# A change to a kernel

A Trainium2 kernel in Tile. Each change is traced through the code before it is run; then its result is given, and at the end why.

## The inputs

The reference program's inputs, by name, type and shape:

~~~text
L0_attn_x: float32 [4, 2048, 512]
L0_attn_ln_g: float32 [512]
L0_attn_ln_b: float32 [512]
L0_attn_W_qkv: float32 [512, 1536]
L0_attn_b_qkv: float32 [1536]
L0_attn_W_gate: float32 [512, 512]
L0_attn_b_gate: float32 [512]
L0_attn_W_proj: float32 [512, 512]
L0_attn_b_proj: float32 [512]
L0_ffn_U1: float32 [512, 128]
L0_ffn_V1: float32 [128, 2048]
L0_ffn_b1: float32 [2048]
L0_ffn_U2: float32 [2048, 128]
L0_ffn_V2: float32 [128, 512]
L0_ffn_b2: float32 [512]
~~~

## The kernel

This version passes the check below.

~~~python
from contextlib import ExitStack
import concourse.bass as bass
import concourse.tile as tile
from concourse import mybir
from concourse._compat import with_exitstack
from concourse.masks import make_identity, make_upper_triangular
F32 = mybir.dt.float32
I32 = mybir.dt.int32
AF = mybir.ActivationFunctionType
ALU = mybir.AluOpType
AX = mybir.AxisListType
P = 128
EPS = 1e-5
@with_exitstack
def tile_linear_attention_block(
    ctx: ExitStack,
    tc: tile.TileContext,
    x: bass.AP,
    ln_g: bass.AP,
    ln_b: bass.AP,
    w_qkv: bass.AP,
    b_qkv: bass.AP,
    w_gate: bass.AP,
    b_gate: bass.AP,
    w_proj: bass.AP,
    b_proj: bass.AP,
    u1: bass.AP,
    v1: bass.AP,
    b1: bass.AP,
    u2: bass.AP,
    v2: bass.AP,
    b2: bass.AP,
    out: bass.AP,
):
    nc = tc.nc
    B, T, D = x.shape
    DH = 32
    H = D // DH
    NK = D // P
    HG = P // DH
    FF = v1.shape[1]
    NF = FF // P
    R = u1.shape[1]
    NJ = 4
    NP = 2
    BT = NP * P
    NC = B * T // P
    SEQ = T // P
    assert D == 512 and R == P and T % (NJ * P) == 0
    xf = x.flatten_outer_dims()
    of = out.flatten_outer_dims()
    const = ctx.enter_context(tc.tile_pool(name="const", bufs=1))
    xp = ctx.enter_context(tc.tile_pool(name="xp", bufs=12))
    work = ctx.enter_context(tc.tile_pool(name="work", bufs=1))
    psum = ctx.enter_context(tc.tile_pool(name="psum", bufs=1, space=bass.MemoryType.PSUM))
    dram = ctx.enter_context(tc.tile_pool(name="dram", bufs=1, space=bass.MemoryType.DRAM))
    def bank(name):
        return psum.tile([P, 512], F32, tag="bank", bufs=6, name=name)
    x_of = {}
    def load_x(c):
        t = xp.tile([P, D], F32, tag="x", name=f"x_{c}")
        nc.sync.dma_start(t, xf[bass.ts(c, P), :])
        x_of[c] = t
    def columns(src, n, name, queue):
        t = const.tile([P, n], F32, tag=name, name=name)
        queue.dma_start(t, src.rearrange("(k p) -> p k", p=P))
        return t
    def weights(src, name):
        k, n = src.shape[0] // P, src.shape[1]
        t = const.tile([P, k, n], F32, tag=name, name=name)
        step = max(1, k // 4)
        pieces = []
        for c in range(0, k, step):
            pieces.append(
                lambda c=c: nc.sync.dma_start(
                    t[:, c : c + step, :],
                    src[c * P : (c + step) * P, :].rearrange("(k p) n -> p k n", p=P),
                )
            )
        return t, pieces
    def load(pieces):
        for piece in pieces:
            piece()
    def row(src, tag, bufs, name, queue):
        t = work.tile([1, D], F32, tag=tag, bufs=bufs, name=name)
        queue.dma_start(t, src.unsqueeze(0))
        return t
    load_x(0)
    bg_one = row(b_gate, "a", 4, "bg_one", nc.scalar)
    bp_one = row(b_proj, "oT", 1, "bp_one", nc.scalar)
    b2_one = row(b2, "back", 1, "b2_one", nc.scalar)
    b_col = columns(ln_b, NK, "b_col", nc.scalar)
    g_col = columns(ln_g, NK, "g_col", nc.scalar)
    B11, B21, B22, T4, T1, T2, T3 = range(7)
    B12 = T3
    NH = NK // 2
    wgv = const.tile([P, 7, NH, D], F32, tag="wgv", name="wgv")
    wqk = const.tile([P, 7, NH, D], F32, tag="wqk", name="wqk")
    def load_half(t, slot, src, half, col):
        for k in range(NH):
            at = (half * NH + k) * P
            nc.sync.dma_start(t[:, slot, k, :], src[at : at + P, col : col + D])
    load_half(wgv, B11, w_gate, 0, 0)
    load_half(wgv, B21, w_gate, 1, 0)
    for c in range(1, NJ):
        load_x(c)
    load_half(wgv, B12, w_qkv, 0, 2 * D)
    load_half(wgv, B22, w_qkv, 1, 2 * D)
    load_half(wqk, B11, w_qkv, 0, 0)
    load_half(wqk, B21, w_qkv, 1, 0)
    bqkv_one = [row(b_qkv[bass.ts(n, D)], "a", 4, f"bqkv_one_{n}", nc.sync) for n in range(3)]
    load_half(wqk, B12, w_qkv, 0, D)
    load_half(wqk, B22, w_qkv, 1, D)
    for c in range(NJ, 2 * NJ):
        load_x(c)
    wp = const.tile([P, NK, D], F32, tag="wp", name="wp")
    for g in range(NK):
        halves = w_proj[bass.ts(g, P), :].rearrange("(two p) n -> two p n", two=2)
        for half in range(2):
            at = (half ^ (g % 2)) * (P // 2)
            nc.sync.dma_start(wp[at : at + P // 2, g, :], halves[half])
    b1_col = columns(b1, NF, "b1_col", nc.sync)
    u1_sb, pieces = weights(u1, "u1_sb")
    load(pieces)
    v1_sb, pieces = weights(v1, "v1_sb")
    load(pieces)
    u2_sb, pieces = weights(u2, "u2_sb")
    load(pieces)
    v2_sb, pieces = weights(v2, "v2_sb")
    load(pieces)
    def rows(t, slots):
        return [t[:, slot, k, :] for slot in slots for k in range(NH)]
    rows_of = [rows(wqk, (B11, B21)), rows(wqk, (B12, B22)), rows(wgv, (B12, B22))]
    rows_gate = rows(wgv, (B11, B21))
    ident = const.tile([P, P], F32, tag="ident", name="ident")
    make_identity(nc, ident)
    causal = const.tile([P, P], F32, tag="causal", name="causal")
    make_upper_triangular(nc, causal, val=1.0, diag=True)
    keep = const.tile([P, NK, P + 1], F32, tag="keep", name="keep")
    nc.gpsimd.memset(keep, 1.0)
    nc.gpsimd.memset(keep[:, :, 0:1], 0.0)
    eps_col = const.tile([P, 1], F32, tag="eps_col", name="eps_col")
    nc.gpsimd.memset(eps_col, EPS)
    first_root = const.tile([P, 1], F32, tag="first_root", name="first_root")
    nc.scalar.activation(first_root, eps_col, AF.Sqrt)
    def new_moments(name):
        return work.tile([P, NJ, nc.vector.BN_AGGR_DIM], F32, tag="mv", bufs=5, name=name)
    def moments(src, mv, j):
        st = work.tile([P, nc.vector.BN_STATS_DIM], F32, tag="st", bufs=3, name="st")
        nc.vector.bn_stats(st, src)
        nc.vector.bn_aggr(mv[:, j, :], st)
    def inverse_root(v, tag, name):
        n = v.shape[-1]
        sd = work.tile([P, 2 * NJ], F32, tag="sd", bufs=2, name=f"sd_{name}")[:, 0:n]
        nc.scalar.activation(sd, v, AF.Sqrt)
        rs = work.tile([P, 2 * NJ], F32, tag=tag, bufs=5, name=f"{tag}_{name}")[:, 0:n]
        nc.vector.reciprocal(rs, sd)
        return rs
    def inverse_root_by_steps(v, tag, name):
        n = v.shape[-1]
        rs = work.tile([P, 2 * NJ], F32, tag=tag, bufs=5, name=f"{tag}_{name}")[:, 0:n]
        nc.gpsimd.tensor_scalar(
            rs.bitcast(I32), v.bitcast(I32), -0.5, float(0x5F3759DF), ALU.mult, ALU.add
        )
        t = work.tile([P, 2 * NJ], F32, tag="newton_t", name=f"newton_t_{name}")[:, 0:n]
        for _ in range(3):
            nc.gpsimd.tensor_mul(t, rs, rs)
            nc.gpsimd.tensor_mul(t, t, v)
            nc.gpsimd.tensor_scalar(t, t, -0.5, 1.5, ALU.mult, ALU.add)
            nc.gpsimd.tensor_mul(rs, rs, t)
        return rs
    def variances(n, name):
        return work.tile([P, 2 * NJ], F32, tag="newton_v", bufs=2, name=f"v_{name}")[:, 0:n]
    def normalizer(mean, rs, name, engine):
        n = rs.shape[-1]
        shift = work.tile([P, NJ], F32, tag="shift", bufs=6, name=f"shift_{name}")[:, 0:n]
        engine.tensor_mul(shift, mean, rs)
        engine.tensor_scalar_mul(shift, shift, -1.0)
        return rs, shift
    def normalized(src, norm, j, name):
        t = work.tile([P, D], F32, tag="xn", bufs=2, name=name)
        rs, shift = norm
        nc.scalar.activation(
            t, src, AF.Identity, scale=rs[:, j : j + 1], bias=shift[:, j : j + 1]
        )
        return t
    def features_first(src, name):
        ps = bank(name)
        for k in range(NK):
            nc.tensor.transpose(ps[:, bass.ts(k, P)], src[:, bass.ts(k, P)], ident)
        return ps.rearrange("p (g t) -> p g t", t=P)
    NQ = P // DH
    def blocks(src, name):
        st = work.tile([P, NQ, NK, DH], F32, tag="blocks", bufs=3, name=f"blocks_{name}")
        nc.vector.transpose(
            st.rearrange("p j k t -> p k j t"), src.rearrange("p (k j m) -> p k j m", k=NK, m=DH)
        )
        return st
    back = []
    def transfers_back():
        while back:
            back.pop(0)()
    def turned_in_quarters(src, to, name):
        st = blocks(src, name)
        dr = dram.tile([P, NQ, P], F32, tag="dr", bufs=6, name=f"dr_{name}")
        nc.sync.dma_start(dr, st.rearrange("p j k t -> p j (k t)"))
        transfers_back()
        def read():
            for i in range(NQ):
                nc.sync.dma_start(
                    to[:, i].rearrange("p k t -> p (k t)"),
                    dr[i * DH : (i + 1) * DH].rearrange("m j f -> j m f"),
                )
        back.append(read)
    features = []
    def features_back():
        while features:
            features.pop(0)()
    def turned(src, new_tile, name):
        st = blocks(src, name)
        dr = dram.tile([DH, NQ, NK, NQ, DH], F32, tag="drn", bufs=2, name=f"drn_{name}")
        for i in range(NQ):
            nc.sync.dma_start(
                dr[:, :, :, i, :].rearrange("m j k t -> m (j k) t"),
                st[i * DH : (i + 1) * DH].rearrange("m j k t -> m (j k) t"),
            )
        features.append(
            lambda: nc.sync.dma_start(
                new_tile().rearrange("p k t -> p (k t)"),
                dr.rearrange("m j k i t -> j m (k i t)"),
            )
        )
    first_norm = {}
    def first_norm_factors(chunks, mv):
        n = len(chunks)
        at = slice(chunks[0] % NJ, chunks[-1] % NJ + 1)
        name = str(chunks[0])
        inverse, engine = inverse_root_by_steps, nc.gpsimd
        if chunks[0] < 2 * NJ:
            inverse, engine = inverse_root, nc.vector
        v = variances(2 * n, name)
        engine.tensor_scalar_add(v[:, 0:n], mv[:, at, 1], EPS)
        engine.tensor_scalar(v[:, n:], mv[:, at, 1], 1.0 + EPS, EPS * EPS, ALU.mult, ALU.add)
        rs = inverse(v, "rs_o", name)
        norm = normalizer(mv[:, at, 0], rs[:, n:], f"o{name}", engine)
        back = work.tile([P, NJ], F32, tag="unscale", bufs=2, name=f"unscale_{name}")[:, 0:n]
        engine.tensor_mul(back, rs[:, 0:n], rs[:, n:])
        engine.tensor_mul(back, back, v[:, n:])
        for n, c in enumerate(chunks):
            first_norm[c] = norm, n, back[:, n : n + 1]
    xlT_of = {}
    def normalize_chunk(c):
        norm, n, _ = first_norm[c]
        xl = normalized(x_of[c], norm, n, f"xl_{c}")
        def new_tile():
            if c not in xlT_of:
                xlT_of[c] = work.tile([P, NK, P], F32, tag="xlT", bufs=2, name=f"xlT_{c}")
            return xlT_of[c]
        if c >= NJ + 2:
            return lambda: turned(xl, new_tile, f"xl_{c}")
        return lambda: nc.scalar.copy(new_tile(), features_first(xl, f"ps_xl_{c}"))
    def project(c, w, name):
        ps = bank(name)
        for k in range(NK):
            nc.tensor.matmul(
                ps, xlT_of[c][:, k, :], w[k], start=(k == 0), stop=(k == NK - 1)
            )
        return ps
    def temp(name):
        return work.tile([P, D], F32, tag="tmp", bufs=5, name=name)
    def gate_of(c):
        ps = project(c, rows_gate, f"ps_g_{c}")
        gate = new_gate(c)
        gate_input(c, gate, ps)
        return gate
    def new_gate(c):
        return work.tile([P, D], F32, tag="gate", bufs=2, name=f"gate_{c}")
    def gate_input(c, gate, product):
        nc.vector.scalar_tensor_tensor(gate, product, first_norm[c][2], bg_row, ALU.mult, ALU.add)
    def sigmoid_of(c, gate):
        total = work.tile([P, 1], F32, tag="total", bufs=NJ, name=f"total_{c}")
        nc.scalar.activation(gate, gate, AF.Sigmoid, accum_out=total)
        rg = work.tile([P, 1], F32, tag="rg", bufs=NJ, name=f"rg_{c}")
        return total, rg
    def gate_factor(total, rg):
        nc.vector.tensor_scalar(rg, total, 1.0 / D, EPS, ALU.mult, ALU.add)
        nc.vector.reciprocal(rg, rg)
    def combinations(c):
        a, b = xlT_of[c], xlT_of[c + 1]
        s = work.tile([P, 4, NH, P], F32, tag="combos", name=f"combos_{c}")
        lo, hi = slice(0, NH), slice(NH, NK)
        nc.gpsimd.tensor_add(s[:, 0], b[:, lo], b[:, hi])
        nc.gpsimd.tensor_sub(s[:, 1], s[:, 0], a[:, lo])
        nc.gpsimd.tensor_sub(s[:, 2], a[:, lo], b[:, lo])
        nc.gpsimd.tensor_sub(s[:, 3], a[:, hi], s[:, 1])
        return s
    def half_product(ps, stationary, w, slot, more=False):
        for k in range(NH):
            nc.tensor.matmul(
                ps,
                stationary[:, k, :],
                w[:, slot, k, :],
                start=(k == 0 and not more),
                stop=(k == NH - 1),
                skip_group_check=True,
            )
    def gates_and_values(c, s, meanwhile):
        a, b = xlT_of[c], xlT_of[c + 1]
        lo, hi = slice(0, NH), slice(NH, NK)
        ps1 = bank(f"ps_g_{c}")
        half_product(ps1, a[:, lo], wgv, B11)
        t1 = temp(f"g1_{c}")
        nc.scalar.copy(t1, ps1)
        ps2 = bank(f"ps_gu_{c}")
        half_product(ps2, s[:, 1], wgv, T2)
        u2 = temp(f"gu2_{c}")
        nc.vector.tensor_add(u2, ps2, t1)
        ps5 = bank(f"ps_g_{c + 1}")
        half_product(ps5, s[:, 2], wgv, T3)
        u3 = temp(f"gu3_{c}")
        nc.vector.tensor_add(u3, ps5, u2)
        meanwhile()
        half_product(ps1, a[:, hi], wgv, B21, more=True)
        g0 = new_gate(c)
        gate_input(c, g0, ps1)
        done = [sigmoid_of(c, g0)]
        half_product(ps5, b[:, hi], wgv, T4, more=True)
        g1 = new_gate(c + 1)
        nc.vector.tensor_add(g1, ps5, u2)
        gate_input(c + 1, g1, g1)
        done.append(sigmoid_of(c + 1, g1))
        loaded = work.tile([P, 1], F32, tag="loaded", name=f"loaded_{c}")
        nc.scalar.activation(loaded, eps_col, AF.Gelu_apprx_tanh)
        ps3 = bank(f"ps_gt_{c}")
        half_product(ps3, s[:, 0], wgv, T1)
        t5 = temp(f"g5_{c}")
        nc.vector.tensor_add(t5, ps3, bqkv_row[:, 2 * D : 3 * D])
        ps4 = bank(f"ps_v_{c}")
        half_product(ps4, s[:, 3], wgv, B22)
        v0, v1 = new_values(c), new_values(c + 1)
        nc.vector.tensor_add(v0, ps4, t5)
        nc.gpsimd.tensor_add(v1, u3, t5)
        nc.gpsimd.tensor_add(v0, v0, u2)
        for n, g in enumerate((g0, g1)):
            gate_factor(*done[n])
            gates[c + n] = g, done[n][1]
        values[c], values[c + 1] = v0, v1
    def queries_and_keys(c, s, first=None, factors=None, queries=None, later=None):
        a, b = xlT_of[c], xlT_of[c + 1]
        bq, bkq = bqkv_row[:, 0:D], bqkv_row[:, D : 2 * D]
        def half(ps, stationary, slot, more=False):
            half_product(ps, stationary, wqk, slot, more)
        def square(c, n, t):
            gate, rg = gates[c]
            nc.vector.scalar_tensor_tensor(t, t, 0.0, gate, ALU.max, ALU.mult)
            if n == 0:
                nc.scalar.activation(t, t, AF.Square, scale=rg)
                nc.scalar.activation(t, t, AF.Identity, bias=eps_col)
                return t
            sq = work.tile([P, D], F32, tag="k", bufs=3, name=f"k_{c}")
            nc.scalar.activation(sq, t, AF.Square, scale=rg)
            return sq
        ps1 = bank(f"ps_q_{c}")
        half(ps1, a[:, 0:NH], B11)
        t1 = temp(f"t1_{c}")
        nc.vector.tensor_add(t1, ps1, bq)
        if first:
            first()
        ps2 = bank(f"ps_u2_{c}")
        half(ps2, s[:, 1], T2)
        u2 = temp(f"u2_{c}")
        nc.vector.tensor_add(u2, ps2, t1)
        half(ps1, a[:, NH:NK], B21, more=True)
        if factors:
            factors()
        nc.vector.tensor_add(t1, ps1, bq)
        q0 = square(c, 0, t1)
        if queries:
            queries()
        ps3 = bank(f"ps_t5_{c}")
        half(ps3, s[:, 0], T1)
        t5 = temp(f"t5_{c}")
        nc.vector.tensor_add(t5, ps3, bkq)
        u4 = temp(f"u4_{c}")
        nc.gpsimd.tensor_add(u4, u2, t5)
        qT0 = turn_queries(c, q0)
        ps5 = bank(f"ps_q_{c + 1}")
        half(ps5, s[:, 2], T3)
        u3 = temp(f"u3_{c}")
        nc.vector.tensor_add(u3, ps5, u2)
        if later:
            later()
        ps4 = bank(f"ps_k_{c}")
        half(ps4, s[:, 3], B22)
        nc.vector.tensor_add(u4, ps4, u4)
        k0 = square(c, 1, u4)
        nc.gpsimd.tensor_add(u3, u3, t5)
        half(ps5, b[:, NH:NK], T4, more=True)
        kq0 = turn_keys(c, k0)
        nc.vector.tensor_add(u2, ps5, u2)
        q1 = square(c + 1, 0, u2)
        k1 = square(c + 1, 1, u3)
        transfers_back()
        def second():
            qT1 = turn_queries(c + 1, q1)
            kq1 = turn_keys(c + 1, k1)
            pairs[c + 1] = k1, qT1, kq1
        pairs[c] = k0, qT0, kq0
        return second
    def values_of(c):
        ps = project(c, rows_of[2], f"ps_v_{c}")
        values[c] = v = new_values(c)
        nc.vector.tensor_add(v, ps, bqkv_row[:, 2 * D : 3 * D])
    def new_values(c):
        return work.tile([P, D], F32, tag="v", bufs=3, name=f"v_{c}")
    state = {"S": None, "sums": None, "bank": None}
    def turn_queries(c, q):
        qT = work.tile([P, NQ, NK, DH], F32, tag="qT", bufs=3, name=f"qT_{c}")
        turned_in_quarters(q, qT, f"q_{c}")
        return qT
    def turn_keys(c, k):
        t = work.tile([P, NQ, NK, DH], F32, tag="kq", bufs=2, name=f"kq_{c}")
        turned_in_quarters(k, t, f"k_{c}")
        nc.gpsimd.tensor_scalar_add(k, k, EPS)
        return t
    def new_keys(c):
        kT = work.tile([P, NK, P + 1], F32, tag="kT", bufs=2, name=f"kT_{c}")
        if c % SEQ == 0:
            nc.gpsimd.memset(kT[:, :, 0:1], 0.0)
        else:
            nc.gpsimd.tensor_copy(kT[:, :, 0:1], state["sums"][:, :, P : P + 1])
        return kT
    def keys_of(kT, kq):
        nc.scalar.activation(
            kT[:, :, 1 : P + 1].rearrange("p k (i t) -> p k i t", t=DH),
            kq.rearrange("p i k t -> p k i t"),
            AF.Identity,
            bias=eps_col,
        )
    def sums_of(c, kT, qT):
        sums = work.tile([P, NK, P + 1], F32, tag="sums", name=f"sums_{c}")
        flat = "p g t -> p (g t)"
        nc.vector.tensor_tensor_scan(
            sums.rearrange(flat),
            keep.rearrange(flat),
            kT.rearrange(flat),
            0.0,
            ALU.mult,
            ALU.add,
        )
        state["sums"] = sums
        qs = work.tile([P, NK, P], F32, tag="qsum", name=f"qsum_{c}")
        nc.gpsimd.tensor_mul(
            qs.rearrange("p k (i t) -> p k i t", t=DH),
            qT.rearrange("p i k t -> p k i t"),
            sums[:, :, 1 : P + 1].rearrange("p k (i t) -> p k i t", t=DH),
        )
        return qs
    def scores_of(c, qT, kT):
        ps = [bank(f"ps_a_{c}_{r}") for r in range(HG)]
        for g in range(NK):
            for r in range(HG):
                rows = slice(r * DH, (r + 1) * DH)
                nc.tensor.matmul(
                    ps[r][:, bass.ts(g, P)],
                    kT[rows, g, 1 : P + 1],
                    qT[rows, :, g, :],
                    start=True,
                    stop=True,
                )
        scores = []
        for r in range(HG):
            a = work.tile([P, NK, P], F32, tag="a", bufs=4, name=f"a_{c}_{r}")
            nc.vector.tensor_tensor(
                a,
                ps[r].rearrange("p (g t) -> p g t", t=P),
                causal.unsqueeze(1).to_broadcast([P, NK, P]),
                ALU.mult,
            )
            scores.append(a)
        return scores
    def inverse_denominators(c, qs):
        back = work.tile([P, NK, P], F32, tag="back", name=f"back_{c}")
        nc.vector.transpose(back.rearrange("p g t -> p (g t)"), qs.rearrange("p g t -> p (g t)"))
        den = work.tile([P, H], F32, tag="den", bufs=2, name=f"den_{c}")
        nc.vector.reduce_sum(den, back.rearrange("p g (r d) -> p (g r) d", d=DH), axis=AX.X)
        nc.vector.tensor_scalar_add(den, den, EPS)
        inverse = work.tile([P, H], F32, tag="inverse", bufs=2, name=f"inverse_{c}")
        one, other = (
            t.rearrange("p (two odd i) -> p two odd i", two=2, odd=2) for t in (den, inverse)
        )
        nc.vector.reciprocal(other[:, :, 0], one[:, :, 0])
        lo, hi = slice(0, P // 2), slice(P // 2, P)
        nc.vector.reciprocal(other[lo, :, 1], one[hi, :, 1])
        nc.vector.reciprocal(other[hi, :, 1], one[lo, :, 1])
        den = inverse
        inv = work.tile([P, NK, P], F32, tag="back", name=f"inv_{c}")
        nc.vector.transpose(
            inv.rearrange("p g t -> p (g t)"), den.unsqueeze(2).to_broadcast([P, H, DH])
        )
        return inv
    def numerators_over(c, num, inv):
        oT = work.tile([P, NK, P], F32, tag="oT", name=f"oT_{c}")
        for odd in range(2):
            by_parity = "p (two odd) t -> p two odd t"
            nc.vector.tensor_tensor(
                oT.rearrange(by_parity, odd=2)[:, :, odd],
                num[odd][:, 0 : 2 * P].rearrange("p (two t) -> p two t", t=P),
                inv.rearrange(by_parity, odd=2)[:, :, odd],
                ALU.mult,
            )
        return oT
    def weighted(c, scores, qT, k, v, inv):
        S = state["S"]
        first = c % SEQ == 0
        num = [bank(f"ps_n_{c}"), bank(f"ps_m_{c}")]
        def place(g, r):
            at = r ^ (g % 2 * 2)
            return num[g % 2][at * DH : (at + 1) * DH, bass.ts(g // 2, P)]
        if not first:
            for g in range(NK):
                for r in range(HG):
                    rows = slice(r * DH, (r + 1) * DH)
                    nc.tensor.matmul(
                        place(g, r),
                        S[rows, g, :],
                        qT[rows, :, g, :],
                        start=(g < 2),
                        stop=False,
                        skip_group_check=True,
                    )
        for g in range(NK):
            for r in range(HG):
                h = g * HG + r
                nc.tensor.matmul(
                    place(g, r),
                    v[:, h * DH : (h + 1) * DH],
                    scores[r][:, g, :],
                    start=first and g < 2,
                    stop=True,
                    skip_group_check=True,
                )
        if inv is None:
            return num
        oT = numerators_over(c, num, inv)
        if c % SEQ != SEQ - 1:
            if first:
                state["bank"] = psum.tile([P, 512], F32, tag="S", name=f"ps_S_{c}")
            for g in range(NK):
                for r in range(HG):
                    h = slice((g * HG + r) * DH, (g * HG + r + 1) * DH)
                    nc.tensor.matmul(
                        state["bank"][r * DH : (r + 1) * DH, bass.ts(g, DH)],
                        k[:, h],
                        v[:, h],
                        start=first and g == 0,
                        stop=True,
                        skip_group_check=True,
                    )
            new = work.tile([P, NK, DH], F32, tag="S", bufs=2, name=f"S_{c}")
            nc.vector.tensor_copy(
                new, state["bank"][:, 0 : NK * DH].rearrange("p (g e) -> p g e", e=DH)
            )
            state["S"] = new
        return oT
    def project_out(c, oT, mv):
        ps = bank(f"ps_p_{c}")
        for g in range(NK):
            nc.tensor.matmul(ps, oT[:, g, :], wp[:, g, :], start=(g == 0), stop=(g == NK - 1))
        xt = x_of[c]
        nc.vector.tensor_add(xt, ps, xt)
        moments(xt, mv, c % NJ)
    x2T_of = {}
    def second_norm(chunks, mv):
        at = slice(chunks[0] % NJ, chunks[-1] % NJ + 1)
        name = str(chunks[0])
        v = variances(len(chunks), f"f{name}")
        nc.gpsimd.tensor_scalar_add(v, mv[:, at, 1], EPS)
        rs = inverse_root_by_steps(v, "rs_f", name)
        norm = normalizer(mv[:, at, 0], rs, f"f{name}", nc.gpsimd)
        def normalize(n, c):
            b, j = divmod(c, NP)
            if b not in x2T_of:
                x2T_of[b] = work.tile([P, NP, NQ, NK, DH], F32, tag="x2T", name=f"x2T_{b}")
            xt = x_of[c]
            x2 = normalized(xt, norm, n, f"x2_{c}")
            nc.gpsimd.tensor_add(xt, xt, b2_row)
            to = x2T_of[b][:, j]
            if c < NC - 1:
                turned_in_quarters(x2, to, f"x2_{c}")
                return None
            return lambda: nc.scalar.copy(
                to.rearrange("p i k t -> p k i t"),
                features_first(x2, f"ps_x2_{c}").rearrange("p k (i t) -> p k i t", t=DH),
            )
        return [lambda n=n, c=c: normalize(n, c) for n, c in enumerate(chunks)]
    def feed_forward(b):
        x2T = x2T_of.pop(b)
        held = {"h": {}}
        def down():
            ps = bank(f"ps_P_{b}")[:, 0:BT]
            for k in range(NK):
                nc.tensor.matmul(
                    ps,
                    u1_sb[:, k, :],
                    x2T[:, :, :, k, :].rearrange("p j i t -> p (j i) t"),
                    start=(k == 0),
                    stop=(k == NK - 1),
                )
            if b < NC // NP - 1:
                held["p"] = work.tile([P, BT], F32, tag="pT", name=f"pT_{b}")
            else:
                held["p"] = temp(f"pT_{b}")[:, 0:BT]
            nc.vector.tensor_copy(held["p"], ps)
        def hidden(f):
            ps = bank(f"ps_h_{b}_{f}")[:, 0:BT]
            nc.tensor.matmul(ps, v1_sb[:, 0, bass.ts(f, P)], held["p"], start=True, stop=True)
            h = work.tile([P, BT], F32, tag="h", bufs=3, name=f"h_{b}_{f}")
            nc.scalar.activation(h, ps, AF.Gelu_apprx_tanh, bias=b1_col[:, f : f + 1])
            held["h"][f] = h
        def gather(f):
            nc.tensor.matmul(
                held["q"], u2_sb[:, f, :], held["h"].pop(f), start=(f == 0), stop=(f == NF - 1)
            )
        def both(f):
            if f < NF:
                hidden(f)
            if f == 2:
                held["q"] = psum.tile([P, 512], F32, tag="acc", name=f"ps_Q_{b}")[:, 0:BT]
            if f >= 2:
                gather(f - 2)
            if f == NF + 1:
                held["qs"] = work.tile([P, BT], F32, tag="pT", name=f"qs_{b}")
                nc.vector.tensor_copy(held["qs"], held["q"])
        def up(j):
            c = b * NP + j
            ps = bank(f"ps_u_{c}")
            nc.tensor.matmul(ps, held["qs"][:, bass.ts(j, P)], v2_sb[:, 0, :], start=True, stop=True)
            xt = x_of.pop(c)
            nc.vector.tensor_add(xt, ps, xt)
            nc.sync.dma_start(of[bass.ts(c, P), :], xt)
        return (
            [down]
            + [lambda f=f: both(f) for f in range(NF + 2)]
            + [lambda j=j: up(j) for j in range(NP)]
        )
    rest = []
    def pump(n):
        for _ in range(min(n, len(rest))):
            rest.pop(0)()
    ones = keep[:, 0, 1 : P + 1]
    bg_row = const.tile([P, D], F32, tag="bg_row", name="bg_row")
    bqkv_row = const.tile([P, 3 * D], F32, tag="bqkv_row", name="bqkv_row")
    bp_row = const.tile([P, D], F32, tag="bp_row", name="bp_row")
    b2_row = const.tile([P, D], F32, tag="b2_row", name="b2_row")
    def spread(to, one, name):
        ps = bank(name)
        nc.tensor.matmul(ps, ones[0:1, :], one, start=True, stop=True)
        return lambda: nc.scalar.copy(to, ps)
    offsets = {}
    def offset_terms(n):
        t = offsets[n] = temp(f"offset_{n}")
        nc.vector.tensor_scalar_mul(t, rows_of[n][0], b_col[:, 0:1])
        for k in range(1, NK):
            nc.vector.scalar_tensor_tensor(
                t, rows_of[n][k], b_col[:, k : k + 1], t, ALU.mult, ALU.add
            )
        nc.vector.tensor_add(t[0:1, :], t[0:1, :], bqkv_one[n])
    def gain_in_weights(n, engine):
        for k in range(NK):
            w, gain = rows_of[n][k], g_col[:, k : k + 1]
            if engine is nc.scalar:
                engine.activation(w, w, AF.Copy, scale=gain)
            else:
                engine.tensor_scalar_mul(w, w, gain)
    def offset_sum(n):
        cols = slice(n * D, (n + 1) * D)
        ps = bank(f"ps_b_{n}")
        nc.tensor.matmul(ps, ones, offsets.pop(n), start=True, stop=True)
        if n == 1:
            nc.vector.tensor_sub(bqkv_row[:, cols], ps, bqkv_row[:, 0:D])
        else:
            nc.scalar.copy(bqkv_row[:, cols], ps)
    ctx.enter_context(tc.manual_schedule())
    mv_first = mv_second = None
    gates, values = {}, {}
    pairs = {}
    keys = {}
    combos = {}
    waiting = []
    def combine(c):
        combos[c] = combinations(c)
    def first_moments(n):
        nonlocal mv_first
        if n >= NC:
            return
        if n % NJ == 0:
            mv_first = new_moments(f"mv_{n // NJ}")
        moments(x_of[n], mv_first, n % NJ)
        if n % NJ == NJ - 1:
            first_norm_factors(range(n + 1 - NJ, n + 1), mv_first)
    def new_keys_in_step(c):
        kT = new_keys(c)
        keys_of(kT, pairs[c][2])
        keys[c] = kT, None
    def sums_and_products(c):
        if c not in keys:
            new_keys_in_step(c)
        kT = keys[c][0]
        keys[c] = kT, sums_of(c, kT, pairs[c][1])
    def scores_in_step(e):
        return scores_of(e, pairs[e][1], keys[e][0])
    def denominators_in_step(e):
        nc.gpsimd.tensor_add(x_of[e], x_of[e], bp_row)
        return inverse_denominators(e, keys[e][1])
    def rest_of_attention(e, scores, inv):
        return weighted(e, scores, pairs[e][1], pairs[e][0], values.pop(e), inv)
    def project_in_step(e, oT):
        nonlocal mv_second
        if e % NJ == 0:
            mv_second = new_moments(f"mv2_{e // NJ}")
        project_out(e, oT, mv_second)
    def nothing():
        pass
    def normalize_pair(c):
        if c < NC:
            return [normalize_chunk(n) for n in (c, c + 1)]
        return []
    def difference(w, to, engine):
        one, other = {T1: (B12, B11), T2: (B22, T1), T3: (B22, B12), T4: (B21, T2)}[to]
        engine.tensor_sub(w[:, to], w[:, one], w[:, other])
    early = work.tile([P, NP, NQ, NK, DH], F32, tag="x2T", name="xlT_early")
    for j in range(NP):
        xlT_of[2 + j] = early[:, j].rearrange("p i k t -> p (i k t)").rearrange(
            "p (k t) -> p k t", t=P
        )
    def sigmoids(chunks, inputs):
        done = [sigmoid_of(c, gate) for c, gate in zip(chunks, inputs)]
        for c, gate, (total, rg) in zip(chunks, inputs, done):
            gates[c] = gate, rg
        def factors():
            for total, rg in done:
                gate_factor(total, rg)
        return factors
    mv = new_moments("mv_0")
    moments(x_of[0], mv, 0)
    first_norm_factors([0], mv)
    spread(bg_row, bg_one, "ps_bg")()
    spread(bp_row, bp_one, "ps_bp")()
    b2_spread = spread(b2_row, b2_one, "ps_b2")
    normalize_chunk(0)()
    for c in range(1, NJ):
        moments(x_of[c], mv, c)
    first_norm_factors(range(1, NJ), mv)
    turn_xl = normalize_chunk(1)
    offset_terms(2)
    g0 = gate_of(0)
    turn_xl()
    offset_terms(0)
    turn_xl = [normalize_chunk(c) for c in (2, 3)]
    g1 = gate_of(1)
    b2_spread()
    gain_in_weights(2, nc.scalar)
    for turn in turn_xl:
        turn()
    offset_sum(2)
    gain_in_weights(0, nc.scalar)
    combine(0)
    offset_terms(1)
    gain_in_weights(1, nc.vector)
    difference(wqk, T1, nc.vector)
    difference(wqk, T2, nc.vector)
    values_of(0)
    offset_sum(0)
    values_of(1)
    difference(wqk, T3, nc.gpsimd)
    difference(wqk, T4, nc.gpsimd)
    offset_sum(1)
    sigmoids((0, 1), (g0, g1))()
    def moments_meanwhile():
        first_moments(NJ)
        first_moments(NJ + 1)
    second = queries_and_keys(0, combos.pop(0), later=moments_meanwhile)
    combine(2)
    second()
    transfers_back()
    g2 = gate_of(2)
    first_moments(NJ + 2)
    first_moments(NJ + 3)
    turn_xl = normalize_pair(NJ)
    g3 = gate_of(3)
    kT = new_keys(0)
    keys_of(kT, pairs[0][2])
    keys[0] = kT, None
    factors = sigmoids((2, 3), (g2, g3))
    values_of(2)
    for n in (8, 9):
        load_x(n)
    held = {}
    def sums_of_first():
        sums_and_products(0)
    def scores_of_first():
        held["scores"] = scores_in_step(0)
    second = queries_and_keys(
        2,
        combos.pop(2),
        sums_of_first,
        factors,
        scores_of_first,
        lambda: new_keys_in_step(1),
    )
    inv = denominators_in_step(0)
    oT = rest_of_attention(0, held["scores"], inv)
    for turn in turn_xl:
        turn()
    sums_and_products(1)
    scores = scores_in_step(1)
    combine(NJ)
    new_keys_in_step(2)
    values_of(3)
    project_in_step(0, oT)
    inv = denominators_in_step(1)
    for to in (T1, T2, T4, T3):
        difference(wgv, to, nc.gpsimd)
    oT = rest_of_attention(1, scores, inv)
    sums_and_products(2)
    scores = scores_in_step(2)
    second()
    transfers_back()
    project_in_step(1, oT)
    inv = denominators_in_step(2)
    waiting += second_norm([0, 1], mv_second)
    oT = rest_of_attention(2, scores, inv)
    for c in range(NJ, NC, 2):
        e = c - 1
        for n in (c + 6, c + 7):
            if n < NC:
                load_x(n)
        held = {}
        def denominators():
            held["inv"] = denominators_in_step(e)
        later = c == NJ
        if later:
            gates_and_values(c, combos[c], lambda: new_keys_in_step(e))
            sums_and_products(e)
            while waiting:
                waiting.pop(0)()
            transfers_back()
            project_in_step(2, oT)
            turn_xl = normalize_pair(c + 2)
        else:
            gates_and_values(c, combos[c], denominators)
        scores = scores_in_step(e)
        def turn_features():
            for turn in turn_xl:
                turn()
        second = queries_and_keys(c, combos.pop(c), later=turn_features if later else None)
        rest += feed_forward((c - 4) // NP)
        pump(1)
        if later:
            denominators()
        oT = rest_of_attention(e, scores, held["inv"])
        features_back()
        second()
        for n in range(c + 4 if later else c + 6, c + 8):
            first_moments(n)
        pump(4)
        project_in_step(e, oT)
        transfers_back()
        pump(2)
        sums_and_products(c)
        waiting += second_norm([e - 1, e], mv_second)
        pump(2)
        scores = scores_in_step(c)
        inv = denominators_in_step(c)
        pump(4)
        while waiting:
            waiting.pop(0)()
        transfers_back()
        oT = rest_of_attention(c, scores, inv)
        if c + 2 < NC:
            combine(c + 2)
        pump(6)
        project_in_step(c, oT)
        if c + 2 < NC:
            pump(len(rest))
            sums_and_products(c + 1)
        for turn in normalize_pair(c + 4):
            turn()
    e = NC - 1
    new_keys_in_step(e)
    scores = scores_in_step(e)
    pump(len(rest))
    sums_and_products(e)
    num = rest_of_attention(e, scores, None)
    waiting += second_norm([e - 1], mv_second)
    rest += feed_forward(NC // NP - 2)
    pump(1)
    inv = denominators_in_step(e)
    pump(3)
    oT = numerators_over(e, num, inv)
    waiting.pop(0)()
    transfers_back()
    pump(2)
    project_in_step(e, oT)
    norm = second_norm([e], mv_second)
    pump(7)
    turn = norm[0]()
    pump(5)
    turn()
    pump(len(rest) - NP)
    last = feed_forward(NC // NP - 1)
    last.pop(0)()
    pump(len(rest))
    rest += last
    pump(len(rest))
_INS = [
    "L0_attn_x",
    "L0_attn_ln_g",
    "L0_attn_ln_b",
    "L0_attn_W_qkv",
    "L0_attn_b_qkv",
    "L0_attn_W_gate",
    "L0_attn_b_gate",
    "L0_attn_W_proj",
    "L0_attn_b_proj",
    "L0_ffn_U1",
    "L0_ffn_V1",
    "L0_ffn_b1",
    "L0_ffn_U2",
    "L0_ffn_V2",
    "L0_ffn_b2",
]
_OUTS = [((4, 2048, 512), "float32")]
def kernel(**inputs):
    import numpy as _np
    import concourse.bacc as _bacc
    import concourse.tile as _tile
    from concourse import mybir as _mybir
    from concourse.bass_utils import run_bass_kernel_spmd as _run
    nc = _bacc.Bacc("TRN2", target_bir_lowering=False, num_devices=1)
    arrays, args = {}, []
    for name in _INS:
        a = _np.ascontiguousarray(inputs[name])
        arrays[f"in_{name}_dram"] = a
        args.append(
            nc.dram_tensor(
                f"in_{name}_dram", a.shape, _mybir.dt.from_np(a.dtype), kind="ExternalInput"
            ).ap()
        )
    for i, (shape, dtype) in enumerate(_OUTS):
        dt = _mybir.dt.from_np(_np.dtype(dtype))
        args.append(nc.dram_tensor(f"out_{i}_dram", shape, dt, kind="ExternalOutput").ap())
    with _tile.TileContext(nc) as tc:
        tile_linear_attention_block(tc, *args)
    r = _run(nc, [arrays], core_ids=[0])
    got = tuple(r.results[0][f"out_{i}_dram"] for i in range(len(_OUTS)))
    return got[0]
~~~

## The check

Each version is built for the chip and then run in the instruction-level simulator with its race detector on. The run must end, and the outputs must be finite and agree with the reference within bounds. A version can fail by a data race, a semaphore race, a deadlock, NaN or inf, wrong values, a read of memory that it has not written, or a refusal by the build. The simulator fills memory that was never written with NaN and refuses most reads of bytes that still belong to an earlier tile. Tile gives a tile its slot at its first write; tiles of one tag take their slots in the order in which the code first writes them, while other ready work may be reordered; a deadlock over slots is found when the kernel is built.

## Change 1, to the kernel above

~~~diff
--- before.py
+++ after.py
@@ -50,7 +50,7 @@
     xf = x.flatten_outer_dims()
     of = out.flatten_outer_dims()
     const = ctx.enter_context(tc.tile_pool(name="const", bufs=1))
-    xp = ctx.enter_context(tc.tile_pool(name="xp", bufs=12))
+    xp = ctx.enter_context(tc.tile_pool(name="xp", bufs=10))
     work = ctx.enter_context(tc.tile_pool(name="work", bufs=1))
     psum = ctx.enter_context(tc.tile_pool(name="psum", bufs=1, space=bass.MemoryType.PSUM))
     dram = ctx.enter_context(tc.tile_pool(name="dram", bufs=1, space=bass.MemoryType.DRAM))
@@ -87,7 +87,7 @@
         return t
     load_x(0)
     bg_one = row(b_gate, "a", 4, "bg_one", nc.scalar)
-    bp_one = row(b_proj, "oT", 1, "bp_one", nc.scalar)
+    bp_one = row(b_proj, "oT", 2, "bp_one", nc.scalar)
     b2_one = row(b2, "back", 1, "b2_one", nc.scalar)
     b_col = columns(ln_b, NK, "b_col", nc.scalar)
     g_col = columns(ln_g, NK, "g_col", nc.scalar)
@@ -113,12 +113,15 @@
     load_half(wqk, B22, w_qkv, 1, D)
     for c in range(NJ, 2 * NJ):
         load_x(c)
-    wp = const.tile([P, NK, D], F32, tag="wp", name="wp")
+    wp = const.tile([P, 7, NH, D // 2], F32, tag="wp", name="wp")
     for g in range(NK):
         halves = w_proj[bass.ts(g, P), :].rearrange("(two p) n -> two p n", two=2)
         for half in range(2):
             at = (half ^ (g % 2)) * (P // 2)
-            nc.sync.dma_start(wp[at : at + P // 2, g, :], halves[half])
+            for col, slot in enumerate(((B11, B12), (B21, B22))[g // NH]):
+                nc.sync.dma_start(
+                    wp[at : at + P // 2, slot, g % NH, :], halves[half][:, bass.ts(col, D // 2)]
+                )
     b1_col = columns(b1, NF, "b1_col", nc.sync)
     u1_sb, pieces = weights(u1, "u1_sb")
     load(pieces)
@@ -178,7 +181,7 @@
         engine.tensor_scalar_mul(shift, shift, -1.0)
         return rs, shift
     def normalized(src, norm, j, name):
-        t = work.tile([P, D], F32, tag="xn", bufs=2, name=name)
+        t = temp(name)
         rs, shift = norm
         nc.scalar.activation(
             t, src, AF.Identity, scale=rs[:, j : j + 1], bias=shift[:, j : j + 1]
@@ -500,7 +503,7 @@
         )
         return inv
     def numerators_over(c, num, inv):
-        oT = work.tile([P, NK, P], F32, tag="oT", name=f"oT_{c}")
+        oT = work.tile([P, NK, P], F32, tag="oT", bufs=2, name=f"oT_{c}")
         for odd in range(2):
             by_parity = "p (two odd) t -> p two odd t"
             nc.vector.tensor_tensor(
@@ -565,11 +568,58 @@
         return oT
     def project_out(c, oT, mv):
         ps = bank(f"ps_p_{c}")
-        for g in range(NK):
-            nc.tensor.matmul(ps, oT[:, g, :], wp[:, g, :], start=(g == 0), stop=(g == NK - 1))
+        for col, slots in enumerate(((B11, B21), (B12, B22))):
+            for g in range(NK):
+                nc.tensor.matmul(
+                    ps[:, bass.ts(col, D // 2)],
+                    oT[:, g, :],
+                    wp[:, slots[g // NH], g % NH, :],
+                    start=(g == 0),
+                    stop=(g == NK - 1),
+                    skip_group_check=True,
+                )
         xt = x_of[c]
         nc.vector.tensor_add(xt, ps, xt)
         moments(xt, mv, c % NJ)
+    def output_combinations(early, late, name):
+        s = work.tile([P, 4, NH, P], F32, tag="combos", name=f"outs_{name}")
+        lo, hi = slice(0, NH), slice(NH, NK)
+        nc.gpsimd.tensor_add(s[:, 0], early[:, lo], early[:, hi])
+        nc.gpsimd.tensor_sub(s[:, 1], s[:, 0], late[:, lo])
+        nc.gpsimd.tensor_sub(s[:, 2], late[:, lo], early[:, lo])
+        nc.gpsimd.tensor_sub(s[:, 3], late[:, hi], s[:, 1])
+        return s
+    def project_two_out(c, early, late, s, mv):
+        lo, hi = slice(0, NH), slice(NH, NK)
+        left, right = slice(0, D // 2), slice(D // 2, D)
+        xe, xl = x_of[c], x_of[c + 1]
+        sums = temp(f"p_{c}")
+        u2, u3 = sums[:, left], sums[:, right]
+        t1 = temp(f"p1_{c}")[:, left]
+        def half_bank(name):
+            return bank(f"ps_{name}_{c}")[:, left]
+        ps5 = half_bank("pt")
+        half_product(ps5, s[:, 0], wp, T1)
+        nc.vector.tensor_add(xe[:, right], ps5, xe[:, right])
+        ps1 = half_bank("p")
+        half_product(ps1, late[:, lo], wp, B11)
+        nc.scalar.copy(t1, ps1)
+        ps6 = half_bank("pu")
+        half_product(ps6, s[:, 1], wp, T2)
+        nc.vector.tensor_add(u2, ps6, t1)
+        half_product(ps1, late[:, hi], wp, B21, more=True)
+        nc.vector.tensor_add(xl[:, left], ps1, xl[:, left])
+        ps7 = half_bank("pv")
+        half_product(ps7, s[:, 2], wp, T3)
+        nc.vector.tensor_add(u3, ps7, u2)
+        half_product(ps5, s[:, 3], wp, B22, more=True)
+        nc.vector.tensor_add(xl[:, right], xl[:, right], u2)
+        nc.vector.tensor_add(xl[:, right], ps5, xl[:, right])
+        half_product(ps7, early[:, hi], wp, T4, more=True)
+        moments(xl, mv, (c + 1) % NJ)
+        nc.vector.tensor_add(xe, xe, sums)
+        nc.vector.tensor_add(xe[:, left], ps7, xe[:, left])
+        moments(xe, mv, c % NJ)
     x2T_of = {}
     def second_norm(chunks, mv):
         at = slice(chunks[0] % NJ, chunks[-1] % NJ + 1)
@@ -586,7 +636,7 @@
             x2 = normalized(xt, norm, n, f"x2_{c}")
             nc.gpsimd.tensor_add(xt, xt, b2_row)
             to = x2T_of[b][:, j]
-            if c < NC - 1:
+            if c < NC - 2:
                 turned_in_quarters(x2, to, f"x2_{c}")
                 return None
             return lambda: nc.scalar.copy(
@@ -687,6 +737,7 @@
     pairs = {}
     keys = {}
     combos = {}
+    results = {}
     waiting = []
     def combine(c):
         combos[c] = combinations(c)
@@ -697,8 +748,8 @@
         if n % NJ == 0:
             mv_first = new_moments(f"mv_{n // NJ}")
         moments(x_of[n], mv_first, n % NJ)
-        if n % NJ == NJ - 1:
-            first_norm_factors(range(n + 1 - NJ, n + 1), mv_first)
+        if n == 2 * NJ - 1:
+            first_norm_factors(range(NJ, 2 * NJ), mv_first)
     def new_keys_in_step(c):
         kT = new_keys(c)
         keys_of(kT, pairs[c][2])
@@ -714,14 +765,21 @@
         nc.gpsimd.tensor_add(x_of[e], x_of[e], bp_row)
         return inverse_denominators(e, keys[e][1])
     def rest_of_attention(e, scores, inv):
-        return weighted(e, scores, pairs[e][1], pairs[e][0], values.pop(e), inv)
-    def project_in_step(e, oT):
+        results[e] = weighted(e, scores, pairs[e][1], pairs[e][0], values.pop(e), inv)
+    def project_in_step(e):
         nonlocal mv_second
         if e % NJ == 0:
             mv_second = new_moments(f"mv2_{e // NJ}")
-        project_out(e, oT, mv_second)
-    def nothing():
-        pass
+        project_out(e, results.pop(e), mv_second)
+    def combine_results(e):
+        combos["out"] = output_combinations(results[e - 1], results[e], e - 1)
+    def project_two_in_step(e):
+        nonlocal mv_second
+        if (e - 1) % NJ == 0:
+            mv_second = new_moments(f"mv2_{e // NJ}")
+        project_two_out(
+            e - 1, results.pop(e - 1), results.pop(e), combos.pop("out"), mv_second
+        )
     def normalize_pair(c):
         if c < NC:
             return [normalize_chunk(n) for n in (c, c + 1)]
@@ -794,46 +852,48 @@
     keys[0] = kT, None
     factors = sigmoids((2, 3), (g2, g3))
     values_of(2)
-    for n in (8, 9):
-        load_x(n)
     held = {}
     def sums_of_first():
         sums_and_products(0)
     def scores_of_first():
         held["scores"] = scores_in_step(0)
+    def features_and_keys():
+        for turn in turn_xl:
+            turn()
+        new_keys_in_step(1)
     second = queries_and_keys(
         2,
         combos.pop(2),
         sums_of_first,
         factors,
         scores_of_first,
-        lambda: new_keys_in_step(1),
+        features_and_keys,
     )
     inv = denominators_in_step(0)
-    oT = rest_of_attention(0, held["scores"], inv)
-    for turn in turn_xl:
-        turn()
+    rest_of_attention(0, held["scores"], inv)
     sums_and_products(1)
     scores = scores_in_step(1)
     combine(NJ)
     new_keys_in_step(2)
+    inv = denominators_in_step(1)
     values_of(3)
-    project_in_step(0, oT)
-    inv = denominators_in_step(1)
+    project_in_step(0)
     for to in (T1, T2, T4, T3):
         difference(wgv, to, nc.gpsimd)
-    oT = rest_of_attention(1, scores, inv)
+    rest_of_attention(1, scores, inv)
     sums_and_products(2)
     scores = scores_in_step(2)
     second()
     transfers_back()
-    project_in_step(1, oT)
+    project_in_step(1)
+    for to in (T1, T2, T4, T3):
+        difference(wp, to, nc.gpsimd)
     inv = denominators_in_step(2)
     waiting += second_norm([0, 1], mv_second)
-    oT = rest_of_attention(2, scores, inv)
+    rest_of_attention(2, scores, inv)
     for c in range(NJ, NC, 2):
         e = c - 1
-        for n in (c + 6, c + 7):
+        for n in (c + 4, c + 5):
             if n < NC:
                 load_x(n)
         held = {}
@@ -846,7 +906,6 @@
             while waiting:
                 waiting.pop(0)()
             transfers_back()
-            project_in_step(2, oT)
             turn_xl = normalize_pair(c + 2)
         else:
             gates_and_values(c, combos[c], denominators)
@@ -859,17 +918,20 @@
         pump(1)
         if later:
             denominators()
-        oT = rest_of_attention(e, scores, held["inv"])
+        rest_of_attention(e, scores, held["inv"])
+        combine_results(e)
         features_back()
         second()
-        for n in range(c + 4 if later else c + 6, c + 8):
+        for n in (c + 4, c + 5):
             first_moments(n)
         pump(4)
-        project_in_step(e, oT)
+        project_two_in_step(e)
         transfers_back()
         pump(2)
         sums_and_products(c)
         waiting += second_norm([e - 1, e], mv_second)
+        if c + 4 < NC:
+            first_norm_factors([c + 4, c + 5], mv_first)
         pump(2)
         scores = scores_in_step(c)
         inv = denominators_in_step(c)
@@ -877,11 +939,10 @@
         while waiting:
             waiting.pop(0)()
         transfers_back()
-        oT = rest_of_attention(c, scores, inv)
         if c + 2 < NC:
             combine(c + 2)
-        pump(6)
-        project_in_step(c, oT)
+        pump(len(rest) - NP)
+        rest_of_attention(c, scores, inv)
         if c + 2 < NC:
             pump(len(rest))
             sums_and_products(c + 1)
@@ -892,22 +953,21 @@
     scores = scores_in_step(e)
     pump(len(rest))
     sums_and_products(e)
-    num = rest_of_attention(e, scores, None)
-    waiting += second_norm([e - 1], mv_second)
+    rest_of_attention(e, scores, None)
     rest += feed_forward(NC // NP - 2)
     pump(1)
     inv = denominators_in_step(e)
     pump(3)
-    oT = numerators_over(e, num, inv)
-    waiting.pop(0)()
-    transfers_back()
+    results[e] = numerators_over(e, results[e], inv)
+    combine_results(e)
     pump(2)
-    project_in_step(e, oT)
-    norm = second_norm([e], mv_second)
-    pump(7)
-    turn = norm[0]()
-    pump(5)
-    turn()
+    project_two_in_step(e)
+    turn_x2 = second_norm([e - 1, e], mv_second)
+    pump(8)
+    turn_x2 = [turn() for turn in turn_x2]
+    pump(4)
+    for turn in turn_x2:
+        turn()
     pump(len(rest) - NP)
     last = feed_forward(NC // NP - 1)
     last.pop(0)()
~~~

### Trace

1. Hunks in order.
 - `xp` goes from 12 to 10 slots.
 - `oT`/`bp_one` get 2 slots.
 - `wp` becomes `[P, 7, NH, 256]`, loaded by 16 half-row DMAs.
 - `normalized` moves from tag "xn" (2 slots) to tag "tmp" (5 slots, shared).
 - `project_out` writes two column halves of one bank.
 - `output_combinations` (tag "combos") and `project_two_out` are new.
 - Chunk 62 of x2 is turned on the PE.
 - `first_norm_factors` runs per pair from chunk 8.
 - `results` carries oT.
 - `turn_xl` for chunks 4, 5 moves into the `later` hook of `queries_and_keys(2)`.
 - `difference(wp, ...)` is new. The loop and tail are reordered.

2. Space per partition: wp grows from 8192 to 7·2·256·4 = 14336 bytes (+6144) and oT by 2048. xp shrinks by 2·2048 = 4096 and xn by 4096. The net is 0 bytes.

3. x slots: 0..7 take eight, and c=4 loads 8, 9 (ten). c=6 loads 10, 11, which need x_0, x_1. `up` pops those in `pump(len(rest))` at the end of c=4. Each later trip repeats this.

4. wp contents: rows g=0,1 go to B11 (left) and B12 (right), g=2,3 to B21 and B22. The half swap `half ^ (g % 2)` is kept. `project_out` reads `slots[g // NH], g % NH`, matching. `difference` overwrites slot 6 (B12, also T3) last, after chunks 0 and 1 are projected. T1=B12-B11, T2=B22-T1, T4=B21-T2 and T3=B22-B12 are all formed from live inputs.

5. Algebra, with A1 = late and A2 = early. s0=A21+A22, s1=s0-A11, s2=A11-A21, s3=A12-s1. Late left = A11·B11+A12·B21 (ps1). Late right = U2+s0·T1+s3·B22, the final ps5 plus u2. Early right = s0·T1+u3. Early left = u2+ps7, with ps7=s2·T3+A22·T4, giving U3+A22·T4. All four match the product.

6. PSUM flags: do two groups in the `project_out` bank hurt? The Trainium skill's PSUM page says a starting matmul clears written bits over the bank, not data. The left group has ended before the right one starts, so no sum is lost. In `project_two_out`, ps1, ps5 and ps7 are separate banks, reopened with `more=True` and no other start between.

7. Shared "combos" slot (1): `queries_and_keys(c)` reads s last in `half(ps4, s[:, 3], B22)`. `combine_results` follows it, `project_two_in_step` consumes that tile, then `combine(c + 2)` writes. `second()` does not read s. oT: chunks e-1 and e occupy two slots, both read before the next is written.

8. Norm factors: c=4 takes moments 8, 9 into columns 0, 1 and c=6 takes 10, 11 into columns 2, 3. "unscale" has 2 slots. The [10, 11] tile replaces [4..7], whose last reader is `gate_input(7)` early in c=6. mv_second changes at e-1 = 4, 8, and so on, while [2, 3] stays in the first.

9. "tmp" now also holds xl tiles. At startup xl_0, xl_1, offset_2, offset_0, xl_2, xl_3 come in turn. xl_0 is read before the sixth, so startup is sound.

10. How strict is order under `manual_schedule`? The passing code has k_0, k_1, k_2 live in tag "k" (3 slots) when `queries_and_keys(2)` writes k_3 on ScalarE. k_0 is last read on the PE in `rest_of_attention(0)`, later in the code. So a slot may wait for a reader later in the text on another engine. Whether one engine's own instructions may swap is not printed.

11. `queries_and_keys(2)`: xl_4 and xl_5 are held, then t1, u2, t5 fill five slots. u4 is first written by `nc.gpsimd.tensor_add(u4, u2, t5)` and needs a sixth. t1 is released by the VectorE transpose in `turn_queries`, another engine, so GpSimd can wait. Next, `nc.vector.tensor_add(u3, ps5, u2)` finds xl_4, xl_5, u2, t5, u4 live. The new hook turns xl_4 with `nc.tensor.transpose` after `half(ps5, ...)`. The PE does not need u3 for that, so a slot frees.

12. `queries_and_keys(4)`: `turn_xl = normalize_pair(c + 2)` has written xl_6 and xl_7 into "tmp". The gate temporaries and x2_0, x2_1 are already consumed. t1, u2, t5 make five, and u4 takes t1's slot after its transpose. At `nc.vector.tensor_add(u3, ps5, u2)` the live set is xl_6, xl_7, u2, t5, u4: five of five.

13. Who can free one?
 - xl_6 and xl_7: chunk 6 meets `c >= NJ + 2`, so `turned` reads them with `nc.vector.transpose` in `blocks`, called from `later()` after u3. That is VectorE again.
 - u4: `nc.vector.tensor_add(u4, ps4, u4)`, later on VectorE.
 - t5: its last read is `nc.gpsimd.tensor_add(u3, u3, t5)`, which needs u3.
 - u2: `nc.vector.tensor_add(u2, ps5, u2)` and `second()`, later still.

 With VectorE in code order, u3 waits for a slot that nothing can free before instructions behind it on VectorE, or one that needs u3, have run: a cycle. The old code held xl_6 and xl_7 in "xn", leaving at most four "tmp" tiles here.

14. Does any freedom break it? If the scheduler lifts the xl_6 transpose over u3, the slot frees, since that transpose needs only xl_6 and a "blocks" slot. The context named `manual_schedule` suggests that order is kept, but its body is not printed.

15. Tail: x2_62 and x2_63 hold two "tmp" slots and are turned by the PE before `temp("pT_31")`. `transfers_back` is dropped only where nothing is queued. No fault is seen.

16. Weighing: values, space, banks and other tags hold. The one serious finding is the "tmp" cycle at c=4 on VectorE. It is certain if each engine keeps code order and absent if ready work may pass a blocked first write. The forecast is a slot deadlock found at build, with real doubt over that freedom.

Verdict before the run: it deadlocks (chance of passing: 40 in 100).

### Result

The version deadlocked.

~~~text
DeadlockException: Deadlock detected!
Tile u3_4_1094 (needed by I-1095, InstTensorTensor from kernel.py::393) is waiting for a slot of tag 'tmp' of pool 'work' (bufs=5); all of that tag's slots are held by t5_4_1082, u2_4_1071, u4_4_1084, xl_6_1031, xl_7_1033.
If the tiles on a line above must be live at the same time, raise bufs= for their tag or give some of them another tag.
  line 1014, in kernel: with _tile.TileContext(nc) as tc:
~~~

## Trying a fix

Steps 12 and 13 found this fault: `u3_4_1094` asks for a sixth "tmp" slot while `xl_6_1031`, `xl_7_1033`, `u2_4_1071`, `t5_4_1082` and `u4_4_1084` hold all five. The repair must run the VectorE transposes of chunks 6 and 7 before that write, which the existing `queries` hook allows.

~~~diff
--- before.py
+++ after.py
@@ -914,5 +914,5 @@
             for turn in turn_xl:
                 turn()
-        second = queries_and_keys(c, combos.pop(c), later=turn_features if later else None)
+        second = queries_and_keys(c, combos.pop(c), queries=turn_features if later else None)
         rest += feed_forward((c - 4) // NP)
         pump(1)
~~~

Before the hook, xl_6, xl_7, t1 and u2 hold four slots. Both transposes then precede t5 on VectorE, so t1, u2, t5, u4 and u3 make five at most. No space is added. "blocks" has three slots, emptied by the DMAs to "drn"; the reads still wait in `features_back`. The main risk is a later fault in the reordered loop or tail that this deadlock hid. Chance of passing: 78 in 100.

The patched version passed the check.

The pass confirms that turning chunks 6 and 7 at the `queries` hook closes the cycle, and that no later fault stops the check; the patched version was not run on a chip. The patch cures the fault and keeps the whole change. What it gives up is order on VectorE: both transposes now stand ahead of t5, u3 and the transpose of q0. The `first` hook, earlier still, was not tried. Moving the transposes was not the only possible repair, as the "must" above suggests: the message also offers more slots for the tag, or another tag for some of its tiles.

## Why change 1 failed

The rule that decides the case comes from the message: a first write waits for a slot of its tag, and here nothing that would free one can go first. Before the change the u3 lines were the same, but xl_6 and xl_7 had the two slots of "xn" to themselves, so turning them after u3 took nothing from "tmp".

On a chip. The build stops while the instructions are being ordered, so no program exists and nothing reaches a chip.

The trace in hindsight. Steps 12 and 13 decided it and hold: the live set was named in full, with an instruction that must run before each can be freed. For u4, step 13 names a read that is not the last: the ScalarE `Square` in `square` comes after it, but that waits for the same VectorE work behind u3, so the cycle stands. Step 14 left open whether the xl_6 transpose could pass the blocked write, because the body of `manual_schedule` is not printed; the result shows that it did not. Step 11's closure for `queries_and_keys(2)`, where xl_4 and xl_5 are turned on the PE, agrees with a build that got as far as u3_4, and the patched version passed with that hook unchanged.

To carry over. When a change moves tiles from their own tag into a shared one, count the live holders at each first write of that tag while they are held. Where they fill its slots, check that some holder's last use can run without that write: it must not stand behind the write on the same engine where that engine keeps code order, as under `manual_schedule`, need its result, or wait, through any chain, for an instruction that does either.
